# A change to a kernel

A Trainium2 kernel in raw Bass for eight cores. Each change is traced through the code before it is run; then its result is given, and at the end why.

## The inputs

From the reference program:

~~~python
kernel_name = 'mk_sandwich_d1_jaxref_1024_f8de48'
def setup_inputs(seed: int = 0):
    np.random.seed(seed)
    _w = jnp.asarray
    def _L0_attn_setup():
        import math
        import jax, jax.numpy as jnp
        import numpy as np
        NUM_HEAD = 16
        BLOCK_SIZE = 2048
        def get_slopes(n):
            def pow2(n):
                start = 2 ** (-2 ** (-(math.log2(n) - 3)))
                return [start * start ** i for i in range(n)]
            if math.log2(n).is_integer():
                return pow2(n)
            c = 2 ** math.floor(math.log2(n))
            return pow2(c) + get_slopes(2 * c)[0::2][:n - c]
        key = jax.random.key(seed)
        ks = jax.random.split(key, 5)
        B, T, C = (4, 2048, 1024)
        x = jax.random.normal(ks[0], (B, T, C), dtype=jnp.float32)
        Wq = 0.02 * jax.random.normal(ks[1], (C, C), dtype=jnp.float32)
        Wk = 0.02 * jax.random.normal(ks[2], (C, C), dtype=jnp.float32)
        Wv = 0.02 * jax.random.normal(ks[3], (C, C), dtype=jnp.float32)
        Wo = 0.02 * jax.random.normal(ks[4], (C, C), dtype=jnp.float32)
        return {'x': x, 'Wq': Wq, 'Wk': Wk, 'Wv': Wv, 'Wo': Wo}
    _L0_attn_in = _L0_attn_setup()
    def _L0_ffn_setup():
        import jax, jax.numpy as jnp
        import numpy as np
        E = 8
        TOP_K = 2
        LN_EPS = 1e-05
        def _layernorm(x, g, b):
            mu = jnp.mean(x, axis=-1, keepdims=True)
            var = jnp.var(x, axis=-1, keepdims=True)
            return (x - mu) * jax.lax.rsqrt(var + LN_EPS) * g + b
        key = jax.random.key(seed)
        ks = jax.random.split(key, 4)
        B, T, H, HF = (4, 2048, 1024, 2048)
        s_in = 1.0 / np.sqrt(H)
        s_hid = 1.0 / np.sqrt(HF)
        return {'x': jax.random.normal(ks[0], (B, T, H), dtype=jnp.float32), 'ln_g': jnp.ones((H,), dtype=jnp.float32), 'ln_b': jnp.zeros((H,), dtype=jnp.float32), 'rW': jax.random.normal(ks[1], (H, E), dtype=jnp.float32) * s_in, 'rb': jnp.zeros((E,), dtype=jnp.float32), 'W1': jax.random.normal(ks[2], (E, H, HF), dtype=jnp.float32) * s_in, 'b1': jnp.zeros((E, HF), dtype=jnp.float32), 'W2': jax.random.normal(ks[3], (E, HF, H), dtype=jnp.float32) * s_hid, 'b2': jnp.zeros((E, H), dtype=jnp.float32)}
    _L0_ffn_in = _L0_ffn_setup()
    _d = {
        "L0_attn_x": _L0_attn_in["x"],
        "L0_attn_Wq": _L0_attn_in["Wq"],
        "L0_attn_Wk": _L0_attn_in["Wk"],
        "L0_attn_Wv": _L0_attn_in["Wv"],
        "L0_attn_Wo": _L0_attn_in["Wo"],
        "L0_ffn_ln_g": _L0_ffn_in["ln_g"],
        "L0_ffn_ln_b": _L0_ffn_in["ln_b"],
        "L0_ffn_rW": _L0_ffn_in["rW"],
        "L0_ffn_rb": _L0_ffn_in["rb"],
        "L0_ffn_W1": _L0_ffn_in["W1"],
        "L0_ffn_b1": _L0_ffn_in["b1"],
        "L0_ffn_W2": _L0_ffn_in["W2"],
        "L0_ffn_b2": _L0_ffn_in["b2"],
    }
    _x0 = _d["L0_attn_x"]
    _d["L0_attn_x"] = jax.random.normal(jax.random.fold_in(jax.random.key(seed), 1), (8, 2048, 1024), dtype=_x0.dtype)
    del _x0
    return _d
~~~

## The kernel

This version passes the check below. Parts that the changes do not touch are left out, as marked.

~~~python
import math
import contextlib
import numpy as np
import concourse.bass as bass
import concourse.mybir as mybir
from concourse.bass_utils import run_bass_kernel_spmd
F32 = mybir.dt.float32
BF16 = mybir.dt.bfloat16
I32 = mybir.dt.int32
AF = mybir.ActivationFunctionType
ALU = mybir.AluOpType
AX = mybir.AxisListType.X
C = 1024
NH = 16
E = 8
HF = 2048
EPS = 1e-5
T = 2048
NC4 = 4
NPL = 23
BSZ = 256
TABR = 7 * 2048 + NPL * BSZ
SPARE = 256
KB = 1024
GRP = []
_f = 0
for _c in range(NC4):
    for _p in range(8):
        GRP.append((_c, _p, _f, 4 * _c + 4))
        _f += 4 * _c + 4
NST = _f
NIT = NST + 2
NG = len(GRP)
STEP = [(g, kb) for g in range(NG) for kb in range(GRP[g][3])]
SUBW = [128, 256] + [512] * 6
PLN = 3
def _slopes(n):
    start = 2 ** (-(2 ** (-(math.log2(n) - 3))))
    return [start * start ** i for i in range(n)]
def _mask_counts():
    cnt, n = {}, 0
    for s, (g, kb) in enumerate(STEP):
        if kb >= 4 * GRP[g][0]:
            n += 1
            cnt[s] = n
    return cnt
class Plan:
    def __init__(self):
# ... lines 49 to 59 left out
        for g in range(NG):
            c, p, f, kn = GRP[g]
            b = f + 2
            nc, np_ = (c, p + 1) if p < 7 else (c + 1, 0)
# ... lines 64 to 71 left out
                parts += [(k, i, npart) for i in range(npart)]
            m = len(its)
            for j, it in enumerate(its):
                lo, hi = -(-j * len(parts) // m), -(-(j + 1) * len(parts) // m)
                mine = parts[lo:hi]
                if lo == len(parts) or parts[lo][1] == 0:
                    self.special(it, due)
                for (k, i, npart) in mine:
                    if i == 0:
                        self.add(k)
                    self.at[it].append((self.num[k], i, npart))
                    if i == npart - 1:
                        self.end[it].append(self.num[k])
                        if k[0] == "O" and k[2] == 1:
                            o = k[1]
                            for nm, dl in (("sa", 1), ("r1", 3), ("x1", 4), ("sx", 5), ("r2", 7), ("u", 8), ("z", 9)):
                                self.pos[nm].setdefault(it + dl, []).append(o)
                            due.append([it + 11, ("Z", o)])
                        if k[0] == "X" and k[1] >= 5:
                            t = k[1]
                            for nm, dl in (("lns", -5), ("lnr", -3), ("lnz", -2)):
                                self.pos[nm].setdefault(max(it + dl, 0), []).append(t)
        assert not due, due
    def add(self, k):
        self.num[k] = len(self.unit)
        self.unit.append(k)
    def whole(self, it, k):
        self.add(k)
        npart = 4 if k[0] in "QKVO" else 1
        for i in range(npart):
            self.at[it].append((self.num[k], i, npart))
        self.end[it].append(self.num[k])
    def special(self, it, due):
        for d in sorted(due):
            if d[0] <= it:
                due.remove(d)
                kind, o = d[1]
                self.whole(it, d[1])
                if kind == "Z":
                    due.append([it + 3, ("R", o)])
                if kind == "R":
                    self.pos["e2"].setdefault(it + 2, []).append(o)
                    due.append([it + 3, ("P", o)])
                return
    def spread(self, c, p):
        o0 = 4 * (c - 1)
        t0 = 4 * (c + 1)
        if c == 0:
            return {0: [("V", t, 1) for t in range(4)] + [("X", 4)], 1: [("X", 5), ("V", 4, 0)],
                    2: [("X", 6), ("V", 4, 1)], 3: [("X", 7), ("V", 5, 0)], 4: [("V", 5, 1), ("V", 6, 0)],
                    5: [("V", 6, 1)], 6: [("V", 7, 0)], 7: [("V", 7, 1)]}[p]
        if c < 3:
            return {0: [("X", t0)],
                    1: [("X", t0 + 1), ("O", o0, 0), ("O", o0, 1)],
                    2: [("X", t0 + 2), ("V", t0, 0), ("V", t0, 1)],
                    3: [("X", t0 + 3), ("O", o0 + 1, 0), ("O", o0 + 1, 1)],
                    4: [("V", t0 + 1, 0), ("V", t0 + 1, 1), ("V", t0 + 2, 0)],
                    5: [("O", o0 + 2, 0), ("O", o0 + 2, 1), ("V", t0 + 2, 1)],
                    6: [("V", t0 + 3, 0), ("V", t0 + 3, 1)],
                    7: [("O", o0 + 3, 0), ("O", o0 + 3, 1)]}[p]
        if p in (1, 2, 4, 5):
            i = {1: 0, 2: 1, 4: 2, 5: 3}[p]
            return [("O", o0 + i, 0), ("O", o0 + i, 1)]
        return []
def build_core_program():
    nc = bass.Bass("TRN2", target_bir_lowering=False)
    def din(name, shape, dt):
        return nc.dram_tensor(name, shape, dt, kind="ExternalInput").ap()
    def dscr(name, shape, dt):
        return nc.dram_tensor(name, shape, dt, kind="Internal").ap()
    x_in = din("x", [T, C], F32)
    wq_in = din("wq", [128, 8, 1024], F32)
    wk_in = din("wk", [128, 8, 1024], F32)
    wv_in = din("wv", [128, 8, 1024], F32)
    wo_in = din("wo", [128, 8, 1024], F32)
    w1_in = din("w1", [E * 4 * 128, 4096], F32)
    w2_in = din("w2", [E * 4 * 128, 4096], F32)
    b1_in = din("b1h", [E * 128, 16], F32)
    b2_in = din("b2h", [E, C], F32)
    rw_in = din("rw", [128, 64], F32)
    cst_in = din("cst", [128, 96], F32)
    bfc_in = din("bfc", [128, 384], BF16)
    f_in = din("fac", [128, 1024], BF16)
    tab0_in = din("tab0", [TABR, 2], F32)
    z0_in = din("z0", [SPARE, C], BF16)
    y_out = nc.dram_tensor("y", [T, C], F32, kind="ExternalOutput").ap()
    x1d = dscr("x1d", [T, C], F32)
    accd = dscr("accd", [T + SPARE, C], F32)
    zd = dscr("zd", [T + SPARE, C], BF16)
    tab = dscr("tab", [TABR, 2], F32)
    tab4 = tab.rearrange("(r two) c -> r (two c)", two=2)
    pl = Plan()
    U = pl.unit
    N = pl.num
    MK = _mask_counts()
    slope = _slopes(NH)
    BLK = [p // 2 + (12 if p % 2 else 0) for p in range(NPL)]
    es = contextlib.ExitStack()
    with es:
        arena = es.enter_context(nc.sbuf_tensor("arena", [128, 208 * KB - 256], mybir.dt.uint8))
        base = nc.lookup_mloc(arena).addr
        def vt(name, shape, dt, off):
            return nc.alloc_sbuf_tensor_at(name, shape, dt, offset=base + off)
        WQ = vt("WQ", [128, 8192], BF16, 0)
        WK = vt("WK", [128, 8192], BF16, 16 * KB)
        WV = vt("WV", [128, 8192], BF16, 32 * KB)
        z1T = [vt("z1Ta", [128, 4096], BF16, 48 * KB), vt("z1Tb", [128, 4096], BF16, 56 * KB)]
        kT = vt("kT", [128, 16384], BF16, 64 * KB)
        VS = vt("VS", [128, 16384], BF16, 96 * KB)
        FS = vt("FS", [128, 1024], BF16, 128 * KB)
        WO = vt("WO", [128, 8192], BF16, 132 * KB)
        aT = [vt("aTa", [128, 4096], BF16, 148 * KB), vt("aTb", [128, 4096], BF16, 156 * KB)]
        slab = [vt("slab%d" % i, [128, 1024], BF16, (164 + 2 * i) * KB) for i in range(4)]
        qT = [vt("qTa", [128, 512], BF16, 172 * KB), vt("qTb", [128, 512], BF16, 173 * KB)]
        stg = vt("stg", [128, 512], F32, 174 * KB)
        den = vt("den", [128, 512], F32, 176 * KB)
        zTr = vt("zTr", [128, 1024], BF16, 178 * KB)
        xr = vt("xr", [128, 1024], F32, 180 * KB)
        z1s = vt("z1s", [128, 1024], BF16, 184 * KB)
        at_ = [vt("at0", [128, 1024], F32, 186 * KB), vt("at1", [128, 1024], F32, 190 * KB)]
        xt_ = [vt("xt0", [128, 1024], F32, 194 * KB), vt("xt1", [128, 1024], F32, 198 * KB)]
        zt = vt("zt", [128, 1024], BF16, 202 * KB)
        CB = 204 * KB
        cst = vt("cstS", [128, 96], F32, CB)
        bfc = vt("bfcS", [128, 384], BF16, CB + 384)
        rwg = vt("rwg", [128, 64], BF16, CB + 1152)
        rwb = vt("rwb", [128, 64], BF16, CB + 1280)
        rbc = vt("rbc", [128, 8], F32, CB + 1408)
        rwf = vt("rwf", [128, 64], F32, CB + 1440)
        st1 = vt("st1", [128, 32], F32, CB + 1696)
        stO = vt("stO", [128, 64], F32, CB + 1824)
        rsc = vt("rsc", [128, 128], F32, CB + 2080)
        mrun = vt("mrun", [128, 8], BF16, CB + 2592)
        mcur = vt("mcur", [128, 32], BF16, CB + 2624)
        epsv = vt("epsv", [128, 2], F32, CB + 2688)
        posi = vt("posi", [128, 4], I32, CB + 2720)
        dat = vt("dat", [128, 8], F32, CB + 2752)
        xh = [vt("xh%d" % i, [128, 1024], F32, (148 + 4 * i) * KB) for i in range(4)]
        z1h = [vt("z1h%d" % i, [128, 1024], BF16, (132 + 2 * i) * KB) for i in range(5)]
        ta = [vt("ta%d" % i, [128, 1024], F32, (64 + 4 * i) * KB) for i in range(4)]
        tx = [vt("tx%d" % i, [128, 1024], F32, (80 + 4 * i) * KB) for i in range(4)]
        tz = [vt("tz%d" % i, [128, 1024], BF16, (96 + 2 * i) * KB) for i in range(4)]
        tzT = [vt("tzT%d" % i, [128, 1024], BF16, (104 + 2 * i) * KB) for i in range(4)]
        tst = vt("tst", [128, 128], F32, 112 * KB)
        trs = vt("trs", [128, 512], F32, 113 * KB)
        tpos = vt("tpos", [128, 8], I32, 115 * KB)
        tdat = vt("tdat", [128, 16], F32, 115 * KB + 64)
        xsc = vt("xsc", [128, 1024], F32, 116 * KB)
        W1s = [vt("W1a", [128, 16384], BF16, 0), vt("W1b", [128, 16384], BF16, 64 * KB)]
        W2s = [vt("W2a", [128, 16384], BF16, 32 * KB), vt("W2b", [128, 16384], BF16, 96 * KB)]
        yb = [vt("yb%d" % i, [128, 2048], F32, (132 + 8 * i) * KB) for i in range(2)]
        hT = vt("hT", [128, 4096], BF16, 148 * KB)
        b2s = [vt("b2a", [128, 1024], F32, 156 * KB), vt("b2b", [128, 1024], F32, 160 * KB)]
        zg = [vt("zg%d" % i, [128, 2048], BF16, (164 + 4 * i) * KB) for i in range(3)]
        zT = [vt("zTa", [128, 2048], BF16, 176 * KB), vt("zTb", [128, 2048], BF16, 180 * KB)]
        b1s = [vt("b1s%d" % i, [128, 16], F32, 186 * KB + 64 * i) for i in range(3)]
        lst = [vt("lst%d" % i, [128, 4], F32, 187 * KB + 32 * i) for i in range(6)]
        toki = [vt("toki%d" % i, [128, 2], I32, 188 * KB + 32 * i) for i in range(6)]
        idx = vt("idx", [128, 7 * NPL], I32, 189 * KB)
        fst = vt("fst", [128, 16 * 20], F32, 190 * KB)
        x1f = vt("x1f", [128, 16384], F32, 64 * KB)
        accf = vt("accf", [128, 16384], F32, 0)
        ident = bfc[:, 0:128]
        ones = bfc[:, 128:256]
        cmask = bfc[:, 256:384]
        rev = cst[:, 0:8]
        kcst = cst[:, 8:16]
        bidx = cst[:, 16:16 + NPL]
        pcol = cst[:, 40:41]
        gcol = cst[:, 41:49]
        bcol = cst[:, 49:57]
        rbrow = cst[:, 57:65]
        tokf = cst[:, 65:81]
        PB = [es.enter_context(nc.psum_tensor("pb%d" % i, [128, 512], F32)) for i in range(8)]
        def pbf(i):
            return PB[i][:, :].bitcast(BF16)
        def ap(t, off, dims):
            a = t if isinstance(t, bass.AP) else t[:, :]
            return bass.AP(tensor=a.tensor, offset=a.offset + off, ap=[a.ap[0]] + dims)
        def sem(name):
            return es.enter_context(nc.semaphore(name))
        s_c, s_c2, s_small = sem("s_c"), sem("s_c2"), sem("s_small")
        s_init = sem("s_init")
        s_xh = [sem("s_xh%d" % i) for i in range(4)]
        s_x, s_st, s_rq, s_z1 = sem("s_x"), sem("s_st"), sem("s_rq"), sem("s_z1")
        s_wq, s_wk = [sem("s_wq%d" % i) for i in range(8)], [sem("s_wk%d" % i) for i in range(8)]
        s_wv, s_wo = [sem("s_wv0"), sem("s_wv1")], sem("s_wo")
        s_fu = sem("s_fu")
        s_f = [sem("s_f0"), sem("s_f1")]
        s_sc, s_ex, s_mk, s_pv = sem("s_sc"), sem("s_ex"), sem("s_mk"), sem("s_pv")
        s_dn, s_nm, s_rc, s_at = sem("s_dn"), sem("s_nm"), sem("s_rc"), sem("s_at")
        s_sa, s_r1, s_x1, s_sx, s_r2, s_u, s_z = (sem("s_sa"), sem("s_r1"), sem("s_x1"), sem("s_sx"), sem("s_r2"),
                                                  sem("s_u"), sem("s_z"))
        s_x0, s_x1s, s_us, s_zs = sem("s_x0"), sem("s_x1s"), sem("s_us"), sem("s_zs")
        s_m, s_d, s_e2, s_ps = sem("s_m"), sem("s_d"), sem("s_e2"), sem("s_ps")
        s_tab, s_ttab = [sem("s_tab0"), sem("s_tab1")], sem("s_ttab")
        s_dd = sem("s_dd")
        s_tx0 = [sem("s_tx0%d" % i) for i in range(4)]
        s_to, s_tsa, s_ta, s_tx, s_tsx, s_tr2, s_tu, s_tz_ = (sem("s_to"), sem("s_tsa"), sem("s_ta"), sem("s_tx"),
                                                             sem("s_tsx"), sem("s_tr2"), sem("s_tu"), sem("s_tz"))
        s_tzt, s_tze, s_trt, s_tlg, s_tm, s_td, s_te2, s_tp, s_tps = (
            sem("s_tzt"), sem("s_tze"), sem("s_trt"), sem("s_tlg"), sem("s_tm"), sem("s_td"), sem("s_te2"),
            sem("s_tp"), sem("s_tps"))
        s_idx = sem("s_idx")
        s_wf = [[sem("s_wf%d_%d" % (h, q)) for q in range(8)] for h in range(2)]
        s_ls = [sem("s_ls%d" % i) for i in range(6)]
        s_li = sem("s_li")
        s_zg = [sem("s_zg%d" % i) for i in range(3)]
        s_b1 = [sem("s_b1%d" % i) for i in range(3)]
        s_b2 = [sem("s_b20"), sem("s_b21")]
        s_t, s_te, s_h, s_ge, s_m2, s_ye, s_y, s_ad = (sem("s_t"), sem("s_te"), sem("s_h"), sem("s_ge"), sem("s_m2"),
                                                       sem("s_ye"), sem("s_y"), sem("s_ad"))
        s_x1l = [sem("s_x1l%d" % i) for i in range(4)]
        s_al = [sem("s_al%d" % i) for i in range(8)]
        s_fs, s_fr, s_fo, s_yo = sem("s_fs"), sem("s_fr"), sem("s_fo"), sem("s_yo")
        def evacuated(e, n):
            e.wait_ge(s_f[n % 2], n // 2 + 1)
        def off0(s):
            g, kb = STEP[s]
            return max(0, kb - 4 * GRP[g][0]) * 128
        block = es.enter_context(nc.Block())
        @block.sync
        def _(e):
            e.dma_start(out=xh[0][:, :], in_=x_in[0:128, :]).then_inc(s_xh[0], 16)
            e.dma_start(out=cst[:, :], in_=cst_in).then_inc(s_c, 16)
            e.dma_start(out=bfc[:, :], in_=bfc_in).then_inc(s_c, 16)
            for t in range(1, 4):
                e.dma_start(out=xh[t][:, :], in_=x_in[t * 128:(t + 1) * 128, :]).then_inc(s_xh[t], 16)
            e.dma_start(out=FS[:, :], in_=f_in).then_inc(s_c2, 16)
            e.dma_start(out=rwf[:, :], in_=rw_in).then_inc(s_c2, 16)
            e.dma_start(out=xr[:, :], in_=x_in[512:640, :]).then_inc(s_x, 16)
            e.dma_start(out=tab, in_=tab0_in).then_inc(s_dd, 16)
            e.dma_start(out=zd[T:T + SPARE, :], in_=z0_in).then_inc(s_dd, 16)
            e.dma_start(out=accd[T:T + SPARE, :], in_=x_in[0:SPARE, :]).then_inc(s_dd, 16)
            for it in range(NIT + 6):
                for t in pl.pos["lns"].get(it + 4, []) if it else \
                        [t for k in range(5) for t in pl.pos["lns"].get(k, [])]:
                    e.wait_ge(s_z1, t)
                    e.dma_start(out=xr[:, :], in_=x_in[t * 128:(t + 1) * 128, :]).then_inc(s_x, 16)
                for o in pl.pos["sa"].get(it, []):
                    if o >= 2:
                        e.wait_ge(s_x1s, 16 * (o - 1))
                        e.wait_ge(s_u, o - 1)
                    e.dma_start(out=xt_[o % 2][:, :], in_=x_in[o * 128:(o + 1) * 128, :]).then_inc(s_x0, 16)
                for o in pl.pos["x1"].get(it - 1, []):
                    e.wait_ge(s_x1, o + 1)
                    e.dma_start(out=x1d[o * 128:(o + 1) * 128, :], in_=xt_[o % 2][:, :]).then_inc(s_x1s, 16)
                    e.wait_ge(s_x1s, 16 * (o + 1))
                for o in pl.pos["z"].get(it - 1, []):
                    e.wait_ge(s_u, o + 1)
                    e.dma_start(out=accd[o * 128:(o + 1) * 128, :], in_=at_[o % 2][:, :]).then_inc(s_us, 16)
                    e.wait_ge(s_z, o + 1)
                    e.dma_start(out=zd[o * 128:(o + 1) * 128, :], in_=zt[:, :]).then_inc(s_zs, 16)
                    e.wait_ge(s_us, 16 * (o + 1))
                    e.wait_ge(s_zs, 16 * (o + 1))
            e.wait_ge(s_sc, 2 * NST)
            for i in range(4):
                e.dma_start(out=tx[i][:, :], in_=x_in[(12 + i) * 128:(13 + i) * 128, :]).then_inc(s_tx0[i], 16)
            for i in range(4):
                o = 12 + i
                e.wait_ge(s_tx, i + 1)
                e.dma_start(out=x1d[o * 128:(o + 1) * 128, :], in_=tx[i][:, :]).then_inc(s_x1s, 16)
                e.wait_ge(s_tz_, i + 1)
                e.dma_start(out=zd[o * 128:(o + 1) * 128, :], in_=tz[i][:, :]).then_inc(s_zs, 16)
                e.wait_ge(s_tu, i + 1)
                e.dma_start(out=accd[o * 128:(o + 1) * 128, :], in_=ta[i][:, :]).then_inc(s_us, 16)
            e.wait_ge(s_x1s, 16 * 16)
            e.wait_ge(s_m2, 16 * 22)
            for k in range(4):
                e.dma_start(out=x1f[:, k * 4096:(k + 1) * 4096].rearrange("p (t c) -> p t c", t=4),
                            in_=x1d[k * 512:(k + 1) * 512, :].rearrange("(t p) c -> p t c", p=128)
                            ).then_inc(s_x1l[k], 16)
            e.wait_ge(s_m2, 16 * 23)
            e.wait_ge(s_ad, 32 * NPL)
            for k in range(8):
                e.dma_start(out=accf[:, k * 2048:(k + 1) * 2048].rearrange("p (t c) -> p t c", t=2),
                            in_=accd[k * 256:(k + 1) * 256, :].rearrange("(t p) c -> p t c", p=128)
                            ).then_inc(s_al[k], 16)
            for t in range(16):
                e.wait_ge(s_fo, t + 1)
                e.dma_start(out=y_out[t * 128:(t + 1) * 128, :], in_=accf[:, t * 1024:(t + 1) * 1024]
                            ).then_inc(s_yo, 16)
            e.wait_ge(s_yo, 16 * 16)
        @block.gpsimd
        def _(e):
            def wqk(dc):
                e.dma_start(out=WQ[:, dc * 1024:(dc + 1) * 1024], in_=wq_in[:, dc, :]).then_inc(s_wq[dc], 16)
                e.dma_start(out=WK[:, dc * 1024:(dc + 1) * 1024], in_=wk_in[:, dc, :]).then_inc(s_wk[dc], 16)
            last_w = e.to_reg(E * 512 - 1)
            last_b2 = e.to_reg(E - 1)
            wqk(0)
            for half in range(2):
                e.dma_start(out=WV[:, :].rearrange("p (cc d) -> p cc d", cc=8)[:, :, half * 512:(half + 1) * 512],
                            in_=wv_in[:, :, half * 512:(half + 1) * 512]).then_inc(s_wv[half], 16)
                if half == 0:
                    wqk(1)
            for dc in range(2, 8):
                wqk(dc)
            for it in range(NIT + 6):
                if it == 10:
                    e.wait_ge(s_fu, N[("X", 4)] + 1)
                    e.dma_start(out=WO[:, :], in_=wo_in.rearrange("p cc d -> p (cc d)")).then_inc(s_wo, 16)
                for n in pl.end[it - 1] if 1 <= it <= NIT else []:
                    if U[n][0] == "P":
                        o = U[n][1]
                        if o == 0:
                            e.wait_ge(s_dd, 48)
                        e.wait_ge(s_ps, o + 1)
                        for k in range(2):
                            e.indirect_dma_start(
                                out=tab, out_offset=bass.IndirectOffsetOnAxis(
                                    posi[:, (o % 2) * 2 + k:(o % 2) * 2 + k + 1], 0),
                                in_=dat[:, (o % 2) * 4 + 2 * k:(o % 2) * 4 + 2 * k + 2], in_offset=None
                            ).then_inc(s_tab[o % 2], 16)
            e.wait_ge(s_fu, N[("K", 3, 7)] + 1)
            for q in range(4):
                e.dma_start(out=W1s[0][:, q * 4096:(q + 1) * 4096], in_=w1_in[q * 128:(q + 1) * 128, :]
                            ).then_inc(s_wf[0][q], 16)
            for q in range(4):
                e.dma_start(out=W2s[0][:, q * 4096:(q + 1) * 4096], in_=w2_in[q * 128:(q + 1) * 128, :]
                            ).then_inc(s_wf[0][4 + q], 16)
            e.wait_ge(s_tps, 1)
            for i in range(4):
                for k in range(2):
                    e.indirect_dma_start(
                        out=tab, out_offset=bass.IndirectOffsetOnAxis(tpos[:, k * 4 + i:k * 4 + i + 1], 0),
                        in_=tdat[:, (i * 2 + k) * 2:(i * 2 + k) * 2 + 2], in_offset=None).then_inc(s_ttab, 16)
            def list_gather(p):
                e.indirect_dma_start(out=lst[p % 6][:, :], out_offset=None, in_=tab4,
                                     in_offset=bass.IndirectOffsetOnAxis(idx[:, p:p + 1], 0)).then_inc(s_ls[p % 6], 16)
            def z_gather(p):
                e.wait_ge(s_li, p + 1)
                if p >= 3:
                    e.wait_ge(s_t, 2 * (p - 2))
                for i in range(2):
                    e.indirect_dma_start(out=zg[p % 3][:, i * 1024:(i + 1) * 1024], out_offset=None, in_=zd,
                                         in_offset=bass.IndirectOffsetOnAxis(toki[p % 6][:, i:i + 1], 0)).then_inc(s_zg[p % 3], 16)
            def b1_gather(p):
                if p >= 3:
                    e.wait_ge(s_ge, 16 * (p - 2))
                e.indirect_dma_start(out=b1s[p % 3][:, :], out_offset=None, in_=b1_in,
                                     in_offset=bass.IndirectOffsetOnAxis(idx[:, 6 * NPL + p:6 * NPL + p + 1], 0)).then_inc(s_b1[p % 3], 16)
            def b2_gather(p):
                if p >= 2:
                    e.wait_ge(s_y, p - 1)
                e.indirect_dma_start(out=b2s[p % 2][:, :], out_offset=None, in_=b2_in,
                                     in_offset=bass.IndirectOffsetOnAxis(idx[:, 5 * NPL + p:5 * NPL + p + 1], 0),
                                     bounds_check=last_b2, oob_is_err=False).then_inc(s_b2[p % 2], 16)
            def w_gather(p, q):
                h = p % 2
                if p >= 2:
                    if q < 4:
                        e.wait_ge(s_h, 16 * (p - 2) + 4 * (q + 1))
                    else:
                        e.wait_ge(s_m2, 16 * (p - 2) + 4 * (q - 3))
                src = w1_in if q < 4 else w2_in
                col = (1 + q % 4) * NPL + p
                dst = W1s[h] if q < 4 else W2s[h]
                e.indirect_dma_start(out=dst[:, (q % 4) * 4096:(q % 4 + 1) * 4096], out_offset=None, in_=src,
                                     in_offset=bass.IndirectOffsetOnAxis(idx[:, col:col + 1], 0),
                                     bounds_check=last_w, oob_is_err=False).then_inc(s_wf[h][q], 16)
            def y_scatter(p):
                e.wait_ge(s_y, p + 1)
                if p >= 1:
                    e.wait_ge(s_ad, 32 * p)
                for i in range(2):
                    e.indirect_dma_start(out=accd, out_offset=bass.IndirectOffsetOnAxis(toki[p % 6][:, i:i + 1], 0),
                                         in_=yb[p % 2][:, i * 1024:(i + 1) * 1024], in_offset=None,
                                         compute_op=ALU.add).then_inc(s_ad, 16)
            e.wait_ge(s_idx, 1)
            e.wait_ge(s_tab[0], 32 * 6)
            e.wait_ge(s_tab[1], 32 * 6)
            e.wait_ge(s_ttab, 16 * 8)
            for p in range(3):
                list_gather(p)
            e.wait_ge(s_zs, 16 * 16)
            z_gather(0)
            b1_gather(0)
            b2_gather(0)
            z_gather(1)
            e.wait_ge(s_us, 16 * 16)
            e.wait_ge(s_x1s, 16 * 16)
            for q in range(8):
                w_gather(1, q)
            b1_gather(1)
            b2_gather(1)
            for p in range(NPL + 1):
                if p + 3 < NPL:
                    if p >= 3:
                        e.wait_ge(s_y, p - 2)
                    list_gather(p + 3)
                if p + 2 < NPL:
                    z_gather(p + 2)
                    b1_gather(p + 2)
                if p >= 1:
                    y_scatter(p - 1)
                    if p + 1 < NPL:
                        b2_gather(p + 1)
                if p + 2 < NPL:
                    for q in range(8):
                        w_gather(p + 2, q)
            e.wait_ge(s_ad, 32 * NPL)
        @block.tensor
        def _(e):
            def unit_part(n, i, npart):
                k = U[n]
                kind = k[0]
                bk = 6 + n % 2
                if i == 0:
                    e.wait_ge(s_f[n % 2], n // 2)
                lo, hi = 8 * i // npart, 8 * (i + 1) // npart
                if kind == "X":
                    t = k[1]
                    e.wait_ge(s_z1, t + 1)
                    src = z1h[t] if t < 5 else z1s
                    for cc in range(8):
                        r = e.transpose(pbf(bk)[:, cc * 128:(cc + 1) * 128], src[:, cc * 128:(cc + 1) * 128], ident)
                elif kind in "QK":
                    c, dc = k[1], k[2]
                    W = WQ if kind == "Q" else WK
                    if i == 0:
                        e.wait_ge((s_wq if kind == "Q" else s_wk)[dc], 16)
                        for t in range(4 * c, 4 * c + 4):
                            evacuated(e, N[("X", t)])
                    for cc in range(lo, hi):
                        r = e.matmul(PB[bk][:, :], W[:, dc * 1024 + cc * 128:dc * 1024 + cc * 128 + 128],
                                     z1T[c % 2][:, cc * 512:(cc + 1) * 512], start=(cc == 0), stop=(cc == 7))
                elif kind == "V":
                    t, half = k[1], k[2]
                    c, j = t // 4, t % 4
                    if i == 0:
                        e.wait_ge(s_wv[half], 16)
                        evacuated(e, N[("X", t)])
                    for cc in range(lo, hi):
                        r = e.matmul(PB[bk][:, :], z1T[c % 2][:, cc * 512 + j * 128:cc * 512 + j * 128 + 128],
                                     WV[:, cc * 1024 + half * 512:cc * 1024 + half * 512 + 512],
                                     start=(cc == 0), stop=(cc == 7))
                elif kind == "O":
                    o, half = k[1], k[2]
                    c, j = o // 4, o % 4
                    if i == 0:
                        e.wait_ge(s_wo, 16)
                        e.wait_ge(s_at, 8 * (c + 1))
                    for cc in range(lo, hi):
                        r = e.matmul(PB[bk][:, :], aT[c % 2][:, cc * 512 + j * 128:cc * 512 + j * 128 + 128],
                                     WO[:, cc * 1024 + half * 512:cc * 1024 + half * 512 + 512],
                                     start=(cc == 0), stop=(cc == 7))
                elif kind == "Z":
                    o = k[1]
                    e.wait_ge(s_z, o + 1)
                    for cc in range(8):
                        r = e.transpose(pbf(bk)[:, cc * 128:(cc + 1) * 128], zt[:, cc * 128:(cc + 1) * 128], ident)
                elif kind == "R":
                    o = k[1]
                    evacuated(e, N[("Z", o)])
                    for cc in range(8):
                        r = e.matmul(PB[bk][:, 0:8], zTr[:, cc * 128:(cc + 1) * 128], rwg[:, cc * 8:cc * 8 + 8],
                                     start=(cc == 0), stop=(cc == 7))
                elif kind == "P":
                    o = k[1]
                    e.wait_ge(s_m, o + 1)
# ... lines 533 to 538 left out
                if i == npart - 1:
                    r.then_inc(s_fu, 1)
            def scores(s):
                g, kb = STEP[s]
                c, p, f, kn = GRP[g]
                q0 = off0(s)
                if kb == 0:
                    evacuated(e, N[("Q", c, p)])
                    evacuated(e, N[("K", c, p)])
                for hp in range(2):
# ... lines 549 to 551 left out
                    e.matmul(PB[2 * (s % 2) + hp][:, q0:512],
                             kT[r0:r0 + 64, p * 2048 + kb * 128:p * 2048 + kb * 128 + 128],
                             qT[g % 2][r0:r0 + 64, q0:512], start=True, stop=True,
                             tile_position=(r0, 0)).then_inc(s_sc, 1)
            def weighted(s):
                g, kb = STEP[s]
                c, p, f, kn = GRP[g]
                q0 = off0(s)
                if kb == 0 and g >= 1:
# ... lines 561 to 589 left out
            for it in range(NIT):
                if it < NST:
                    scores(it)
                for (n, i, npart) in pl.at[it]:
# ... lines 594 to 598 left out
            def out_part(i, lo, hi):
                for cc in range(lo, hi):
                    for half in range(2):
                        r = e.matmul(PB[tbk[i][half]][:, :], aT[1][:, cc * 512 + i * 128:cc * 512 + i * 128 + 128],
                                     WO[:, cc * 1024 + half * 512:cc * 1024 + half * 512 + 512],
                                     start=(cc == 0), stop=(cc == 7))
                return r
            e.wait_ge(s_ex, 2 * NST)
            e.wait_ge(s_at, 31)
            out_part(0, 0, 7)
# ... lines 609 to 645 left out
            def turn(p):
                e.wait_ge(s_zg[p % 3], 32 * (p // 3 + 1))
                for k in range(2):
                    if p >= 1:
                        e.wait_ge(s_te, 2 * (p - 1) + k + 1)
                    for j in range(4):
                        for i in range(2):
                            cc = 4 * k + j
                            r = e.transpose(pbf(6 + k)[:, j * 256 + i * 128:j * 256 + i * 128 + 128],
                                            zg[p % 3][:, i * 1024 + cc * 128:i * 1024 + cc * 128 + 128], ident)
                    r.then_inc(s_t, 1)
            e.wait_ge(s_tps, 1)
            turn(0)
            for p in range(NPL):
                h = p % 2
                e.wait_ge(s_te, 2 * (p + 1))
                for fc in range(16):
                    if fc % 4 == 0:
                        e.wait_ge(s_wf[h][fc // 4], 16 * (p // 2 + 1))
                    if 16 * p + fc >= 2:
                        e.wait_ge(s_ge, 16 * p + fc - 1)
                    for cc in range(8):
                        w0 = (fc // 4) * 4096 + cc * 512 + (fc % 4) * 128
                        r = e.matmul(PB[4 + fc % 2][:, 0:256], W1s[h][:, w0:w0 + 128],
                                     zT[h][:, cc * 256:(cc + 1) * 256], start=(cc == 0), stop=(cc == 7))
                    r.then_inc(s_h, 1)
# ... lines 672 to 675 left out
                for fc in range(16):
                    e.wait_ge(s_ge, 16 * p + fc + 1)
                    if fc % 4 == 0:
                        e.wait_ge(s_wf[h][4 + fc // 4], 16 * (p // 2 + 1))
                    for i in range(2):
                        for hs in range(2):
                            r = e.matmul(PB[2 * i + hs][:, :], hT[:, fc * 256 + i * 128:fc * 256 + i * 128 + 128],
                                         W2s[h][:, fc * 1024 + hs * 512:fc * 1024 + hs * 512 + 512],
                                         start=(fc == 0), stop=(fc == 15))
                    r.then_inc(s_m2, 1)
        @block.scalar
        def _(e):
            def rs(st, v, o):
                e.activation(st[:, o:o + 1], st[:, v:v + 1], AF.Ln, bias=epsv[:, 0:1], scale=1.0)
                e.drain()
                return e.activation(st[:, o + 1:o + 2], st[:, o:o + 1], AF.Exp, bias=0.0, scale=-0.5)
            def rs2(st, v, o):
                e.activation(st[:, o:o + 1], st[:, v:v + 1], AF.Ln, bias=epsv[:, 0:1], scale=1.0)
                e.drain()
                e.activation(st[:, o + 1:o + 2], st[:, o:o + 1], AF.Exp, bias=0.0, scale=-0.5)
                e.activation(st[:, o + 2:o + 3], st[:, o:o + 1], AF.Exp, bias=0.0, scale=-1.0)
                e.drain()
                e.activation(st[:, o + 3:o + 4], st[:, o + 2:o + 3], AF.Ln, bias=epsv[:, 1:2], scale=-EPS)
                e.drain()
                return e.activation(st[:, o + 4:o + 5], st[:, o + 3:o + 4], AF.Exp, bias=0.0, scale=-0.5)
            def ln_r(t):
                sp = st1[:, (t % 2) * 16:(t % 2) * 16 + 16]
                e.wait_ge(s_st, t + 1)
                rs(sp, 13, 14).then_inc(s_rq, 1)
# ... lines 705 to 707 left out
            for it in range(NIT + 20):
                if it < NST:
                    g, kb = STEP[it]
                    c, p, f, kn = GRP[g]
                    q0 = off0(it)
                    w = SUBW[p]
                    for hp in range(2):
                        h = 2 * p + hp
                        e.wait_ge(s_sc, 2 * it + hp + 1)
                        if it >= 4:
                            e.wait_ge(s_pv, it - 3)
# ... lines 719 to 724 left out
                for g in range(NG):
                    c, p, f, kn = GRP[g]
                    if f + kn + 1 == it:
                        e.wait_ge(s_pv, f + kn)
# ... lines 729 to 735 left out
                for n in pl.end[it] if it < NIT else []:
                    if U[n][0] == "O":
                        o, half = U[n][1], U[n][2]
                        e.wait_ge(s_fu, n + 1)
                        if o >= 2 and half == 0:
                            e.wait_ge(s_us, 16 * (o - 1))
                            e.wait_ge(s_z, o - 1)
                        e.copy(at_[o % 2][:, half * 512:(half + 1) * 512], PB[6 + n % 2][:, :]
                               ).then_inc(s_f[n % 2], 1)
                for t in pl.pos["lnr"].get(it, []):
# ... lines 746 to 756 left out
            def norm_in(i):
                st = tst[:, i * 32:i * 32 + 32]
                e.wait_ge(s_tsa, i + 1)
                rs(st, 13, 14)
                e.activation(st[:, 24:25], st[:, 12:13], AF.Copy, bias=0.0, scale=-1.0)
                e.drain()
                e.activation(st[:, 25:26], st[:, 24:25], AF.Copy, bias=0.0, scale=st[:, 15:16])
                e.drain()
                for half in range(2):
                    r = e.activation(ta[i][:, half * 512:(half + 1) * 512], PB[tbk[i][half]][:, :], AF.Identity,
                                     bias=st[:, 25:26], scale=st[:, 15:16])
                r.then_inc(s_ta, 1)
            def second(i):
                st = tst[:, i * 32:i * 32 + 32]
                e.wait_ge(s_tsx, i + 1)
                rs2(st, 17, 18).then_inc(s_tr2, 1)
            def evac_z(i):
                e.wait_ge(s_tzt, i + 1)
                e.copy(tzT[i][:, :], pbf(tbk[i][0])).then_inc(s_tze, 1)
# ... lines 776 to 805 left out
        def _(e):
            def stats(st, so, do, b0, b1):
                e.bn_stats(st[:, so:so + 6], b0)
                e.bn_stats(st[:, so + 6:so + 12], b1)
                e.drain()
                return e.bn_aggr(st[:, do:do + 2], st[:, so:so + 12])
            def halves(b):
                return b[:, 0:512], b[:, 512:1024]
            def ln_s(t):
                sp = st1[:, (t % 2) * 16:(t % 2) * 16 + 16]
                xb = xh[t] if t < 4 else xr
                if t < 4:
                    e.wait_ge(s_xh[t], 16)
                else:
                    e.wait_ge(s_x, 16 * (t - 3))
                if t >= 2:
                    e.wait_ge(s_z1, t - 1)
                stats(sp, 0, 12, *halves(xb)).then_inc(s_st, 1)
            def ln_z(t):
                sp = st1[:, (t % 2) * 16:(t % 2) * 16 + 16]
                xb = xh[t] if t < 4 else xr
                zb = z1h[t] if t < 5 else z1s
                e.wait_ge(s_rq, t + 1)
                if t >= 6:
                    e.wait_ge(s_fu, N[("X", t - 1)] + 1)
                e.tensor_scalar(zb[:, :], xb[:, :], sp[:, 12:13], sp[:, 15:16], ALU.subtract, ALU.mult
                                ).then_inc(s_z1, 1)
            def top2(q, nt, logits, bc_rb, rel):
                def b3(off):
                    return ap(q, off, [[8, nt], [1, 8]])
                def col(off):
                    return ap(q, off, [[1, nt]])
                def spread(off):
                    return ap(q, off, [[1, nt], [0, 8]])
# ... lines 840 to 865 left out
            def picks(q, nt, tok, dt_):
                s = 48 * nt
                e.tensor_scalar(ap(q, s + 14 * nt, [[1, nt]]), ap(q, s + 13 * nt, [[1, nt]]), 1.0, None, ALU.add)
                e.drain()
                e.reciprocal(ap(q, s + 15 * nt, [[1, nt]]), ap(q, s + 14 * nt, [[1, nt]]))
                e.drain()
                e.tensor_copy(ap(dt_, 1, [[4, nt]]), ap(q, s + 15 * nt, [[1, nt]]))
                e.tensor_tensor(ap(dt_, 3, [[4, nt]]), ap(q, s + 15 * nt, [[1, nt]]), ap(q, s + 13 * nt, [[1, nt]]),
                                ALU.mult)
                e.tensor_copy(ap(dt_, 0, [[4, nt], [2, 2]]), ap(tok, 0, [[1, nt], [0, 2]]))
            def rows(q, nt, ranks, rel, pos):
                s = 48 * nt
                for k in range(2):
                    r = e.tensor_tensor(ap(q, (32 + 8 * k) * nt, [[8, nt], [1, 8]]), ranks,
                                        ap(q, (16 + 8 * k) * nt, [[8, nt], [1, 8]]), ALU.mult)
                if rel is not None:
                    r.then_inc(rel, 1)
                e.drain()
                e.reduce_sum(ap(q, s + 6 * nt, [[1, 2 * nt]]), ap(q, 32 * nt, [[8, 2 * nt], [1, 8]]), axis=AX)
                e.drain()
                return e.tensor_tensor(pos, ap(q, s + 6 * nt, [[1, 2 * nt]]), ap(q, s + 8 * nt, [[1, 2 * nt]]), ALU.add)
            def evac(n):
                k = U[n]
                kind = k[0]
                bk = 6 + n % 2
                e.wait_ge(s_fu, n + 1)
                if kind == "X":
                    t = k[1]
# ... lines 894 to 950 left out
            for it in range(NIT + 20):
# ... lines 952 to 959 left out
                for g in range(NG):
                    c, p, f, kn = GRP[g]
                    if f + kn + 1 == it:
                        e.wait_ge(s_pv, f + kn)
# ... lines 964 to 969 left out
                for o in pl.pos["sa"].get(it, []):
                    evacuated(e, N[("O", o, 0)])
                    evacuated(e, N[("O", o, 1)])
                    if o >= 2:
                        e.wait_ge(s_r2, o - 1)
                    stats(stO[:, (o % 2) * 32:(o % 2) * 32 + 32], 0, 12, *halves(at_[o % 2])).then_inc(s_sa, 1)
                for o in pl.pos["x1"].get(it, []):
                    st = stO[:, (o % 2) * 32:(o % 2) * 32 + 32]
                    e.wait_ge(s_r1, o + 1)
                    e.wait_ge(s_x0, 16 * (o + 1))
                    e.tensor_scalar(at_[o % 2][:, :], at_[o % 2][:, :], st[:, 12:13], st[:, 15:16],
                                    ALU.subtract, ALU.mult)
                    e.drain()
                    e.tensor_tensor(xt_[o % 2][:, :], at_[o % 2][:, :], xt_[o % 2][:, :], ALU.add).then_inc(s_x1, 1)
                    e.drain()
                for o in pl.pos["sx"].get(it, []):
                    stats(stO[:, (o % 2) * 32:(o % 2) * 32 + 32], 0, 16, *halves(xt_[o % 2])).then_inc(s_sx, 1)
                for o in pl.pos["u"].get(it, []):
                    st = stO[:, (o % 2) * 32:(o % 2) * 32 + 32]
                    e.wait_ge(s_r2, o + 1)
                    e.tensor_scalar(at_[o % 2][:, :], xt_[o % 2][:, :], st[:, 16:17], st[:, 19:20],
                                    ALU.subtract, ALU.mult).then_inc(s_u, 1)
                    e.drain()
                for o in pl.pos["z"].get(it, []):
                    st = stO[:, (o % 2) * 32:(o % 2) * 32 + 32]
                    if o >= 1:
                        e.wait_ge(s_fu, N[("Z", o - 1)] + 1)
                        e.wait_ge(s_zs, 16 * o)
                    e.tensor_scalar(zt[:, :], at_[o % 2][:, :], st[:, 22:23], None, ALU.mult).then_inc(s_z, 1)
                for g in range(NG):
                    c, p, f, kn = GRP[g]
                    if f + kn + 2 == it:
                        if p == 0 and c >= 2:
                            e.wait_ge(s_fu, N[("O", 4 * (c - 2) + 3, 1)] + 1)
                        if p < PLN:
                            e.wait_ge(s_dn, g + 1)
# ... lines 1006 to 1013 left out
            def t_stats(i):
                e.wait_ge(s_to, i + 1)
                stats(tst[:, i * 32:i * 32 + 32], 0, 12, PB[tbk[i][0]][:, :], PB[tbk[i][1]][:, :]).then_inc(s_tsa, 1)
            def t_x1(i):
                st = tst[:, i * 32:i * 32 + 32]
                e.wait_ge(s_ta, i + 1)
                e.wait_ge(s_tx0[i], 16)
                e.tensor_tensor(tx[i][:, :], ta[i][:, :], tx[i][:, :], ALU.add).then_inc(s_tx, 1)
                e.drain()
                stats(st, 0, 16, *halves(tx[i])).then_inc(s_tsx, 1)
            def t_z(i):
                st = tst[:, i * 32:i * 32 + 32]
                e.wait_ge(s_tr2, i + 1)
                e.tensor_scalar(ta[i][:, :], tx[i][:, :], st[:, 16:17], st[:, 19:20], ALU.subtract, ALU.mult
                                ).then_inc(s_tu, 1)
                e.drain()
                e.tensor_scalar(tz[i][:, :], ta[i][:, :], st[:, 22:23], None, ALU.mult).then_inc(s_tz_, 1)
# ... lines 1031 to 1095 left out
            def tokens(p):
                e.wait_ge(s_ls[p % 6], 16 * (p // 6 + 1))
                if p >= 6:
                    e.wait_ge(s_ad, 32 * (p - 5))
                e.tensor_copy(toki[p % 6][:, :], ap(lst[p % 6], 0, [[2, 2]])).then_inc(s_li, 1)
            def turned(p):
                for k in range(2):
                    e.wait_ge(s_t, 2 * p + k + 1)
                    for j in range(4):
                        cc = 4 * k + j
                        r = e.tensor_scalar(zT[p % 2][:, cc * 256:(cc + 1) * 256], pbf(6 + k)[:, j * 256:(j + 1) * 256],
                                            gcol[:, cc:cc + 1], bcol[:, cc:cc + 1], ALU.mult, ALU.add)
                    r.then_inc(s_te, 1)
# ... lines 1109 to 1142 left out
def _host_consts():
    import ml_dtypes
    BF = ml_dtypes.bfloat16
# ... lines 1146 to 1166 left out
    def f32(a):
        return np.asarray(a, np.float32)
    def by_col(w):
        return np.ascontiguousarray(f32(w).reshape(8, 128, 8, 128).transpose(1, 2, 0, 3).reshape(128, 8, 1024))
    def by_row(w):
        return np.ascontiguousarray(f32(w).reshape(8, 128, 1024).transpose(1, 0, 2))
# ... lines 1173 to 1192 left out
~~~

## The check

Each version is built for the chip and then run in the instruction-level simulator with its race detector on. The run must end, and the outputs must be finite and agree with the reference within bounds. A version can fail by a data race, a semaphore race, a deadlock, NaN or inf, wrong values, a read of memory that it has not written, or a refusal by the build. The simulator fills memory that was never written with NaN and refuses most reads of bytes that still belong to an earlier tile.

## Change 1, to the kernel above

~~~diff
--- before.py
+++ after.py
@@ -209,7 +209,7 @@
         xh = [vt("xh%d" % i, [128, 1024], F32, (148 + 4 * i) * KB) for i in range(4)]
         z1h = [vt("z1h%d" % i, [128, 1024], BF16, (132 + 2 * i) * KB) for i in range(5)]
         ta = [vt("ta%d" % i, [128, 1024], F32, (64 + 4 * i) * KB) for i in range(4)]
-        tx = [vt("tx%d" % i, [128, 1024], F32, (80 + 4 * i) * KB) for i in range(4)]
+        tx = [xt_[0], xt_[1], xr, at_[1]]
         tz = [vt("tz%d" % i, [128, 1024], BF16, (96 + 2 * i) * KB) for i in range(4)]
         tzT = [vt("tzT%d" % i, [128, 1024], BF16, (104 + 2 * i) * KB) for i in range(4)]
         tst = vt("tst", [128, 128], F32, 112 * KB)
@@ -324,7 +324,11 @@
                     e.dma_start(out=zd[o * 128:(o + 1) * 128, :], in_=zt[:, :]).then_inc(s_zs, 16)
                     e.wait_ge(s_us, 16 * (o + 1))
                     e.wait_ge(s_zs, 16 * (o + 1))
-            e.wait_ge(s_sc, 2 * NST)
+            e.wait_ge(s_u, 12)
+            e.wait_ge(s_us, 16 * 12)
+            e.wait_ge(s_x1s, 16 * 12)
+            e.wait_ge(s_z, 12)
+            e.wait_ge(s_z1, 16)
             for i in range(4):
                 e.dma_start(out=tx[i][:, :], in_=x_in[(12 + i) * 128:(13 + i) * 128, :]).then_inc(s_tx0[i], 16)
             for i in range(4):
@@ -367,7 +371,28 @@
                     wqk(1)
             for dc in range(2, 8):
                 wqk(dc)
+            def first_w1(q):
+                e.dma_start(out=W1s[0][:, q * 4096:(q + 1) * 4096], in_=w1_in[q * 128:(q + 1) * 128, :]
+                            ).then_inc(s_wf[0][q], 16)
+            def first_w2(q):
+                e.dma_start(out=W2s[0][:, q * 4096:(q + 1) * 4096], in_=w2_in[q * 128:(q + 1) * 128, :]
+                            ).then_inc(s_wf[0][4 + q], 16)
+            it_c3 = GRP[24][2]
             for it in range(NIT + 6):
+                if it == it_c3 + 4:
+                    e.wait_ge(s_fu, N[("K", 3, 0)] + 1)
+                    e.wait_ge(s_fu, N[("V", 15, 1)] + 1)
+                    for q in range(3):
+                        first_w2(q)
+                if it == it_c3 + 16 * 2 + 4:
+                    e.wait_ge(s_fu, N[("K", 3, 3)] + 1)
+                    first_w1(0)
+                    first_w1(2)
+                if it == it_c3 + 16 * 6 + 4:
+                    e.wait_ge(s_fu, N[("K", 3, 7)] + 1)
+                    first_w1(1)
+                    first_w1(3)
+                    first_w2(3)
                 if it == 10:
                     e.wait_ge(s_fu, N[("X", 4)] + 1)
                     e.dma_start(out=WO[:, :], in_=wo_in.rearrange("p cc d -> p (cc d)")).then_inc(s_wo, 16)
@@ -383,13 +408,6 @@
                                     posi[:, (o % 2) * 2 + k:(o % 2) * 2 + k + 1], 0),
                                 in_=dat[:, (o % 2) * 4 + 2 * k:(o % 2) * 4 + 2 * k + 2], in_offset=None
                             ).then_inc(s_tab[o % 2], 16)
-            e.wait_ge(s_fu, N[("K", 3, 7)] + 1)
-            for q in range(4):
-                e.dma_start(out=W1s[0][:, q * 4096:(q + 1) * 4096], in_=w1_in[q * 128:(q + 1) * 128, :]
-                            ).then_inc(s_wf[0][q], 16)
-            for q in range(4):
-                e.dma_start(out=W2s[0][:, q * 4096:(q + 1) * 4096], in_=w2_in[q * 128:(q + 1) * 128, :]
-                            ).then_inc(s_wf[0][4 + q], 16)
             e.wait_ge(s_tps, 1)
             for i in range(4):
                 for k in range(2):
~~~

### Trace

1. The diff, in order.
 - `tx = [xt_[0], xt_[1], xr, at_[1]]`: the tail's x tiles leave 80–96 KB for 194, 198, 180 and 190 KB.
 - Sync: `wait_ge(s_sc, 2 * NST)` goes. Waits on s_u 12, s_us 192, s_x1s 192, s_z 12 and s_z1 16 replace it.
 - Gpsimd: eight first-block weight loads move into the `it` loop in three batches behind s_fu. The old block, with its one wait `N[("K", 3, 7)] + 1`, goes.

2. Shapes and names. All four `tx` entries are [128, 1024] F32, as before, and all are defined above the new line. The x loads are F32 to F32 from sync, which is legal. The weight loads cast F32 to BF16 and stay on gpsimd, where the Trainium skill's DMA page puts casts.

3. Are xt_[0] and xt_[1] free when the loads issue? O units exist only for o = 0..11: `spread` gives o0 = 0, 4, 8 for c = 1, 2, 3.
 - The last x1d stores, o = 10 and 11, are covered by s_x1s 192.
 - The last vector reader of xt_ is the `u` op, covered by s_u 12.
 - The `sx` statistics precede `u` through s_sx, the scalar engine and s_r2.
 
 These are the totals the loop produces (12 increments, or 12 × 16), so the waits can be met and cannot pass early.

4. Is at_[1] free? Its last user is o = 11: an accd store (s_us 192) and the zt op, which reads at_ (s_z 12). The scalar copies into it come before the statistics. For xr, the last reader is `ln_z(15)`, and s_z1 reaches 16 there. The last xr load completed before `ln_s(15)`, which waits on s_x. Each new destination has its own closing wait.

5. What else did the s_sc wait protect? It kept the x loads off kT (64–96 KB), and those loads no longer go there. The remaining tail buffers in that region are ta, tz and tst. `t_stats` waits for s_to and `norm_in` waits for s_tsa. PE reaches the tail's `out_part` after every score and weighted matmul, and its matmuls complete in program order. Thus ta, tst and tz are still written after the last kT or VS read. The lines that raise s_to are left out, but `t_stats` reads banks that this tail fills.

6. Weight slots. `W1s[0]` is 0–32 KB in 8 KB chunks.
 - q0 covers WQ dc 0–3, and q1 covers WQ dc 4–7.
 - q2 covers WK dc 0–3, and q3 covers WK dc 4–7.
 - W2 q0 and q1 cover WV at 32–48 KB.
 - W2 q2 is z1Ta at 48–56 KB, and q3 is z1Tb at 56–64 KB.

7. First batch, at it_c3 + 4: W2 q0–q2. GRP[24] is (3, 0), so it_c3 is its first step. V(15,1) is the last V unit (c = 2, p = 6), and its wait frees WV. z1Ta serves c = 0 and 2. Its last readers are Q/K(2,7), made during group (2,6), while K(3,0) is made during (2,7). s_fu counts units in issue order and PE finishes in order, so the K(3,0) count covers them. Does an evacuation write z1Ta later? X(12..15) belong to c = 3 and go to z1Tb, and c = 3 has no X units. This batch is clear.

8. Second batch, at it_c3 + 36: W1 q0 and q2 behind K(3,3). Later units use dc 4..7, so WQ and WK dc 0–3 are finished once Q(3,3) is also done. The Q/K order within a group is in left-out lines. The removed wait freed the whole of WQ on K(3,7) alone, which requires Q(3,7) to precede K(3,7), and one generator places every group. z1Tb is untouched here.

9. Third batch, at it_c3 + 100: W1 q1, q3 and W2 q3 behind K(3,7). This is the old wait, and it covers the last WQ, WK and z1Tb readers. NST is it_c3 + 128, so the branch is reached. Each s_wf[0][q] gets exactly one +16: q of W1 is {0, 2, 1, 3} and of W2 is {0, 1, 2, 3}. `first_w2` indexes 4 + q.

10. Can a blocked gpsimd queue starve a P unit that PE needs? Gpsimd also issues the table scatters, and posi/dat have two slots. K(3,3) is made at about it_c3 + 34. P(8) follows O(8), from (3,1), by 23 steps, near +55, and its slot needs P(6)'s scatter, issued well before +36. K(3,7) falls at about +98. P(10) may wait there, but P(11) needs only P(9), near +70. P(10) itself needs P(8). No cycle forms with two slots. The exact `evac` waits are left out.

11. New overlaps after the attention phase.
 - tx[0] and tx[1] at 194–202 KB meet no FFN tile.
 - tx[3] at 190–194 KB meets `fst` (1280 bytes at 190 KB). Its printed semaphores belong to the final normalisation, after the accf loads, which sync issues behind `wait_ge(s_x1s, 16 * 16)`. Its use lies in left-out lines.
 - idx ends at 189 KB + 644 bytes, below at_[1].
 - tx[2] = xr at 180–184 KB meets zT[1] exactly.

12. Does zT[1]'s first write, `turned(1)`, follow the x1d store that reads tx[2]? Gpsimd issues `z_gather(1)` before its own wait on s_x1s 256, so that wait does not cover it. The printed chain is s_zs 256, z_gather(1), s_zg[1], turn(1), s_t 3, turned(1). Vector's own reads of tx[2] come earlier in its own queue, with the `e.drain()` of `t_z` behind them. The remaining reader is the sync DMA `x1d[o...] <- tx[2]`.

13. What does s_zs 256 imply about that store? Sync issues x1d for i = 2, then zd and accd for i = 2, then x1d and zd for i = 3, on one queue. All have 128 rows, so k = 16 and both use every engine. The skill's DMA page says that, when a later descriptor of one queue on one engine completes, an earlier one has finished reading. It also makes the completion increment a write that lands after earlier writes of that engine. s_zs at 256 needs all 16 engines of the i = 3 zd store. The read of tx[2] is therefore finished before z_gather(1), and only the read matters for this overwrite. A detector that credits only a DMA's own semaphore could still object, unless vector runs `tokens(3)`, whose list gather is behind the s_x1s wait, before `turned(1)`. That order is left out.

14. Do reads of x1d still wait for the data? Sync's x1f loads keep the s_x1s 256 wait, so early reuse of tx does not expose stale DRAM.

15. Weighing. Weights, counts and tail loads all close. The riskiest access is the `turned(1)` write over tx[2]; it is closed by the `e.wait_ge(s_zs, 16 * 16)` ahead of z_gather(0), through same-queue read completion, though not by s_x1s itself. If anything fails, it would be a race reported there. The forecast is a pass with moderate confidence.

Verdict before the run: it passes the check (chance of passing: 60 in 100).

### Result

The version passed the check. It also gave the right result on a Trainium2 chip.

## Why change 1 passed

A near version failed with a data race:

~~~text
RaceCondition: Single-core race (core 0)
WRITE(idx_139) without proper synchronization with prior op READ(at0_65) that updates s_x1s to 256, but this WRITE only waited on s_x1s >= 192. The prior op is SDMA packets on HWDGE queue of SP (qSPDynamicHW) engines 0,1,2,3,4,5,6,7,8,9,10,11,12,13,14,15 (#84 on engine 0).
Prior Instruction I-348 :  SP DMACopy out=[dt.float32@x1d_set+1966080:[[1024, 128], [1, 1024]]] in=[dt.float32@at0_65_set:[[1024, 128], [1, 1024]]] queue=qSPDynamicHW mode=Copy oob_is_err=True cce_op=AluOpType.bypass single_packet=False ant_dge_precooked=True  update:S[s_x1s]+=16
[cut]
~~~

From that version to this one:

~~~diff
--- before.py
+++ after.py
@@ -210,5 +210,5 @@
         z1h = [vt("z1h%d" % i, [128, 1024], BF16, (132 + 2 * i) * KB) for i in range(5)]
         ta = [vt("ta%d" % i, [128, 1024], F32, (64 + 4 * i) * KB) for i in range(4)]
-        tx = [xt_[0], xt_[1], xr, at_[0]]
+        tx = [xt_[0], xt_[1], xr, at_[1]]
         tz = [vt("tz%d" % i, [128, 1024], BF16, (96 + 2 * i) * KB) for i in range(4)]
         tzT = [vt("tzT%d" % i, [128, 1024], BF16, (104 + 2 * i) * KB) for i in range(4)]
~~~

Two of the tail's x tiles, `tx[2]` and `tx[3]`, now share bytes with buffers of the later phases, whose first writes must follow the reads by the `x1d` stores; `tx[3]` is where the near version broke this. In the near version it was `at_[0]`, at 186–190 KB. `idx` begins at 189 KB and takes 7 × 23 × 4 = 644 bytes, so the `idx` write fell inside the last store's source. That write had only `s_x1s >= 192` behind it, while the store I-348 raises the semaphore to 256. The message names exactly this pair.

The near version differs only in the last entry of `tx = [xt_[0], xt_[1], xr, at_[1]]`. `at_[1]` begins at 190 KB, above the end of `idx`. The later buffer that shares its bytes is `fst`. No printed line uses `fst`; if it serves only the final normalisation, it is written after the `accf` loads, which sync issues behind `wait_ge(s_x1s, 16 * 16)`.

`xr` equals `zT[1]`. Its path is `wait_ge(s_zs, 16 * 16)` before the z gathers, then the transposes, then `turned(1)`. The x1d stores precede the last zd store on sync's queue, and the Trainium skill's DMA page says an earlier descriptor on one engine's queue has finished reading when a later one completes. Which order the detector credited is not printed.

The loads into the four tiles are closed by s_u 12, s_us 192, s_x1s 192, s_z 12 and s_z1 16.

The trace in hindsight. The forecast was right. Step 11 decided it: "idx ends at 189 KB + 644 bytes, below at_[1]" is the margin the near version lacked. The final weighing instead named `turned(1)` over `xr` as riskiest; the result shows that pair raised no report, without telling which wait was credited. Step 5 is false in "The remaining tail buffers in that region are ta, tz and tst": `tzT`, `trs`, `tpos`, `tdat` and `xsc` also lie at 104–120 KB. Steps 5, 8, 10, 11 and 13 rested partly on left-out lines (s_to, the Q/K order, `evac`, the use of `fst`, vector's order); the simulator pass and the right result on the chip met no failure there.

To carry over. When a DMA source is moved onto reused SBUF bytes, list by byte range every later-phase buffer there and check that its first write comes after that DMA's own last read; an offset one buffer lower can decide it.
